# A change to a kernel

A Trainium2 kernel in raw Bass. Each change is traced through the code before it is run; then its result is given, and at the end why.

## The inputs

From the reference program:

~~~python
kernel_name = 'mk_macaron_d1_jaxref_r8_7745a9'
~~~

The reference program's inputs, by name, type and shape:

~~~text
L0_attn_x: float32 [8, 1024, 128]
L0_attn_Wq: float32 [128, 128]
L0_attn_bq: float32 [128]
L0_attn_Wk: float32 [128, 128]
L0_attn_bk: float32 [128]
L0_attn_Wv: float32 [128, 128]
L0_attn_bv: float32 [128]
L0_attn_Wo: float32 [128, 128]
L0_attn_bo: float32 [128]
L0_ffn_wqkv: float32 [2, 128, 1536]
L0_ffn_q_scale: float32 [2, 64]
L0_ffn_k_scale: float32 [2, 64]
L0_ffn_wo: float32 [2, 512, 128]
L0_ffn_ln_g: float32 [2, 128]
L0_ffn_ln_b: float32 [2, 128]
L0_ffn_w1: float32 [2, 128, 682]
L0_ffn_b1: float32 [2, 682]
L0_ffn_w2: float32 [2, 341, 128]
L0_ffn_b2: float32 [2, 128]
~~~

## The kernel

This version passes the check below. Parts that the changes do not touch are left out, as marked.

~~~python
from contextlib import ExitStack
import numpy as np
import concourse.bass as bass
from concourse import mybir
F32 = mybir.dt.float32
BF16 = mybir.dt.bfloat16
ACT = mybir.ActivationFunctionType
ALU = mybir.AluOpType
AX_X = mybir.AxisListType.X
P = 128
HEADS, DH, WIN = 8, 64, 64
INNER = HEADS * DH
HALF = P // 2
DEPTH = 2
LAYERS = 2 * DEPTH
HID = int(P * 4 * 2 / 3)
HID_CHUNKS = [(c, min(P, HID - c)) for c in range(0, HID, P)]
GROUP = 4
# ... lines 19 to 25 stand in the diff
def rotary_tables(n):
    half = np.arange(0, DH, 2, dtype=np.float32)
    inv_freq = (1.0 / (10000.0 ** (half / DH).astype(np.float64))).astype(np.float32)
    t = np.arange(n, dtype=np.float32)
    freqs = (t[:, None] * inv_freq[None, :]).astype(np.float64)
    base = ((half + 0.4 * DH) / (1.4 * DH)).astype(np.float32)
# ... lines 32 to 38 stand in the diff
    return out.astype(np.float32)
def window_masks():
    i = np.arange(P)[:, None] % WIN
# ... lines 42 to 47 left out
        self.L, self.row, self.n, self.m = L, row, n, m
class Group:
    def __init__(self, L, row, n, pairs, i):
        self.L, self.row, self.n, self.pairs, self.i = L, row, n, pairs, i
# ... lines 52 to 54 left out
def wait(engine, semaphore, value):
    if value > 0:
        engine.wait_ge(semaphore, value)
def before(t, k, times=1):
    return times * (t.n + 1 - k)
def macaron(nc, x_in, wq_in, bq_in, wk_in, bk_in, wv_in, bv_in, wo_att_in, bo_in,
            wqkv_in, qs_in, ks_in, wo_in, lng_in, lnb_in, w1_in, b1_in, w2_in, b2_in,
            rot_in, mask_in, id_in, out):
    B, N, D = x_in.shape
    MT = N // P
    NT = B * MT
    NG = NT // GROUP
# ... lines 67 to 71 left out
    with ExitStack() as ctx:
        sb = lambda n, s, dt=F32: ctx.enter_context(nc.sbuf_tensor(n, s, dt))
        sem = lambda n: ctx.enter_context(nc.semaphore(n))
        X = sb("X", [P, NT, D])
        Y = sb("Y", [P, NT, D])
        ident = sb("ident", [P, P])
        neg_half = sb("neg_half", [P, 16])
        ones_row = sb("ones_row", [1, P])
        psum = ctx.enter_context(nc.psum_tensor("psum", [P, 8 * BANK], F32))
        def bank(i, lo=0, hi=BANK, rows=slice(0, P)):
            return psum[rows, i * BANK + lo:i * BANK + hi]
        wqkv = sb("wqkv", [P, 3 * INNER])
        wo = sb("wo", [P, INNER // P, P])
# ... lines 85 to 94 left out
        sin = sb("sin", [P, MT, 2, DH])
        mask = sb("mask", [P, 2, BANK], BF16)
        ident16 = sb("ident16", [P, P], BF16)
        windows16 = sb("windows16", [P, P], BF16)
# ... lines 99 to 114 stand in the diff
            sb(n, [P, MT]) for n in ("half_even", "half_diff", "half_diff_sq", "spread", "spread_eps"))
        mean, var_eps, rstd = (sb(n, [P, 2, MT]) for n in ("mean", "var_eps", "rstd"))
        hid2 = sb("hid2", [P, 2, GCOLS])
# ... lines 118 to 120 left out
        shared = sb("shared", [P, 10 * N])
        h = shared[:, 0:3 * N].rearrange("p (i m d) -> p i m d", i=3, m=MT)
# ... lines 123 to 135 stand in the diff
        xT = qk_cos[:]
# ... lines 137 to 155 left out
        (ident_in, consts_in, consts_done, wa_in, w1_in_sem, w2_in_sem, scales_in, b1_psum, tables_ready,
# ... lines 157 to 170 stand in the diff
         vo_ready, shift_ready, ones_done, g_scores, th_half_ready, th_full_ready, mix_ready, theta_ready,
         top_ready, bias_ready, g_probs_ready, pT_psum, pT_ready, out_psum, g_rsum_ready, g_o, x_ready) = map(
            sem, """w_in wt_psum wt_ready fold_psum fold_ready xT_psum xT_ready proj_psum proj_ready vo_psum
            vo_ready shift_ready ones_done g_scores th_half_ready th_full_ready mix_ready theta_ready
# ... lines 175 to 178 left out
        heads = lambda t: t.rearrange("p (h d) -> p h d", d=DH)
        def tile_at(L, row):
            return Tile(L, row, L * NT + row, row % MT) if 0 <= row < NT else None
        def group_at(L, row):
            return Group(L, row, L * NG + row, L * NP + row // 2, row % 2) if 0 <= row < NG else None
# ... lines 184 to 187 left out
        def fills(L, g):
            return over(L) and g - NG >= -4
# ... lines 190 to 212 left out
        def pair(L, g, c):
            k = 3 * (g - two_pairs_from(L)) + c
# ... lines 215 to 228 stand in the diff
                return None
# ... lines 230 to 234 left out
        def _(sp):
# ... lines 236 to 277 left out
            def load_global():
                sp.wait_ge(pv_ready, NT * DEPTH)
                for i, t in enumerate((wq_in, wk_in, wv_in, wo_att_in)):
                    sp.dma_start(w_att[:, i, :], t).then_inc(w_in, 16)
                for i, t in enumerate((bq_in, bk_in, bv_in)):
                    sp.dma_start(bias[:, i:i + 1], t.rearrange("(p o) -> p o", o=1)).then_inc(w_in, 16)
                sp.dma_start(bo, bo_in.rearrange("(o p) -> o p", o=1)).then_inc(w_in, 16)
            def store(b):
# ... lines 286 to 292 stand in the diff
                    sp.dma_start(vprev[0:WIN, t.m % 4], lo).then_inc(vprev_ready[t.m % 4], 16)
# ... lines 294 to 315 left out
            sp.dma_start(rot[:], rot_in.rearrange("t (m p) d -> p t m d", p=P)).then_inc(consts_in, 16)
# ... lines 317 to 319 left out
            sp.dma_start(mask32, mask_in.rearrange("t p c -> p t c")).then_inc(consts_in, 16)
# ... lines 321 to 327 stand in the diff
        @block.gpsimd
# ... lines 329 to 340 stand in the diff
                wait(pool, z_ready, 2 * GROUP * (pairs - 1))
                nc.gpsimd.tensor_tensor(rstd[:, pairs % 2, :], var_eps[:, pairs % 2, :], neg_half[:, 0:MT],
                                        ALU.pow).then_inc(rstd_ready, 1)
            def normalise(T, rows):
# ... lines 345 to 350 left out
                nc.gpsimd.tensor_tensor(ln_rstd[:, q:q + n], ln_rstd[:, q:q + n], neg_half[:, 0:n],
                                        ALU.pow).then_inc(ln_root, 1)
                pool.wait_ge(ln_root, len(units))
                for i, row in enumerate(rows):
                    nc.gpsimd.tensor_scalar(Y[:, row, :], X[:, row, :], ln_moments[:, q + i, 0:1],
# ... lines 356 to 364 stand in the diff
                    deviation(L, 0)
                if s == NT - 1:
                    deviation(L, 1)
            def halves(L, g):
# ... lines 369 to 388 left out
        @block.scalar
# ... lines 390 to 406 stand in the diff
                x = x_bank(t)
                nc.scalar.copy(hT[0:HALF, t.m * P:(t.m + 1) * P], bank(x, 0, P, slice(0, HALF))).then_inc(hT_ready, 1)
# ... lines 409 to 415 stand in the diff
                wait(act, v_psum, before(t, 0))
# ... lines 417 to 423 stand in the diff
                    act.wait_ge(probsT_psum, 2 * t.n + i + 1)
                    wait(act, pv_ready, before(t, 1))
                    nc.scalar.copy(probsT[:, cols], bank(6 + i)).then_inc(probsT_ready, 1)
            def rotated(t):
                wait(act, scores_ready, before(t, 2))
                if t.row == 0 and t.L == DEPTH:
                    act.wait_ge(out_psum, NT)
                act.wait_ge(qkT_psum, 2 * t.n + 1)
                src = bank(0).rearrange("p (c n) -> p c n", n=P)
                nc.scalar.copy(kT[:, (t.m + 1) % 4, :, 0:WIN], src[:, :, WIN:P]).then_inc(kT_ready, 1)
                nc.scalar.copy(kT[:, t.m % 4, :, WIN:KT], src).then_inc(kT_ready, 1)
                act.wait_ge(qkT_psum, 2 * t.n + 2)
                nc.scalar.copy(qT[:, t.m % 2].rearrange("p c n -> p (c n)"), bank(qT_bank(t))).then_inc(qT_ready, 1)
            def normal(t):
                act.wait_ge(zT_psum, t.n + 1)
                wait(act, ag_psum, 3 * t.n)
                nc.scalar.copy(zT, bank(7 if t.row else 0)).then_inc(zT_ready, 1)
            def gated(t, c):
                size = HID_CHUNKS[c][1]
                act.wait_ge(ag_psum, 3 * t.n + c + 1)
                wait(act, hid_ready, 3 * t.n + c - 2)
                if c == 0:
                    act.wait_ge(b1_ready, 2 * t.L + 2)
# ... lines 447 to 478 stand in the diff
                gated(t, 0)
                if new:
                    tokens(new)
# ... lines 482 to 485 left out
                if new:
                    squares(new, 1)
# ... lines 488 to 494 stand in the diff
                for kind, i in first_pieces(L, g):
# ... lines 496 to 511 left out
            def global_slot(k):
                if t := query_at(k - 1):
# ... lines 514 to 519 left out
                    nc.scalar.activation(g_probs[:, q, :], theta[:, q, :], ACT.Exp, bias=bias_top[:, q:q + 1],
                                         scale=0.1).then_inc(g_probs_ready, 1)
                if t := query_at(k + 1):
# ... lines 523 to 530 left out
                    nc.scalar.activation(th_half[:, t.m % 2, :], s, ACT.Tanh, bias=shift[:, t.par, t.m, 1:2],
                                         scale=0.5).then_inc(th_half_ready, 1)
# ... lines 533 to 547 left out
        def _(dve):
# ... lines 549 to 565 left out
            def gate_biases(L):
# ... lines 567 to 570 left out
                last = HID_CHUNKS[-1][1]
# ... lines 572 to 586 left out
            def maxima(t):
                for i in range(2):
                    s = bank(3 + i).rearrange("p (h k) -> p h k", k=P)
                    wait(dve, scores_ready, before(t, 0))
                    wait(dve, probs_ready, before(t, 1, 2))
# ... lines 592 to 617 stand in the diff
                wait(dve, sum_ready, before(t, 2))
                wait(dve, qkr_ready, before(t, 2))
# ... lines 620 to 625 left out
            def keys(t):
                dve.wait_ge(sq_ready, 2 * t.n + 2)
                cos_part(t, 1)
                wait(dve, floor_ready, before(t, 1))
                nc.vector.tensor_reduce(ssq[:], sq[:].rearrange("p (h d) -> p h d", d=DH), AX_X,
# ... lines 631 to 641 stand in the diff
                dve.wait_ge(h_in[pairs % 3], 48 * (pairs // 3 + 1))
                for m in range(MT):
                    nc.vector.bn_stats(stats[:, m, :], hp[:, m, :]).then_inc(stats_ready, 1)
                dve.wait_ge(stats_ready, MT * (pairs + 1))
# ... lines 646 to 666 left out
            def product(t, c):
                size = HID_CHUNKS[c][1]
                dve.wait_ge(gate_ready, 3 * t.n + c + 1)
                wait(dve, mlp_ready, t.n - 1)
                nc.vector.scalar_tensor_tensor(
                    out=hid[c][0:size, t.i, :], in0=bank(pair(t.L, t.row, c)[0][0], rows=slice(0, size)),
                    scalar=b1g[0:size, 0, c:c + 1], in1=gate[c][0:size, :],
                    op0=ALU.add, op1=ALU.mult).then_inc(hid_ready, 1)
# ... lines 675 to 691 left out
            def residual(t):
                dve.wait_ge(mlp_ready, t.n + 1)
                y = Y[:, t.row * GROUP:(t.row + 1) * GROUP, :].rearrange("p m d -> p (m d)")
                nc.vector.tensor_tensor(y, bank(6), y, ALU.add).then_inc(y_ready, 1)
                if t.L % DEPTH == DEPTH - 1:
                    half_done(t)
            def local_slot(L, s):
# ... lines 699 to 720 stand in the diff
                    keys(t)
# ... lines 722 to 734 left out
                if s == NT - 2:
                    centre(group_at(L, 1))
                if s == NT - 1:
# ... lines 738 to 745 stand in the diff
                if u := group_at(L, g + 1):
                    centre(u)
                if u := group_at(L, g - 2):
# ... lines 749 to 842 left out
            nc.vector.memset(neg_half[:], -0.5).then_inc(consts_done, 1)
            nc.vector.memset(ones_row[:], 1.0).then_inc(consts_done, 1)
# ... lines 845 to 851 stand in the diff
            dve.wait_ge(ident_in, 16)
            nc.vector.tensor_copy(ident16[:], ident[:]).then_inc(consts_done, 1)
# ... lines 854 to 860 left out
            residual(group_at(LAYERS - 1, NG - 2))
            residual(group_at(LAYERS - 1, NG - 1))
        @block.tensor
# ... lines 864 to 872 stand in the diff
                        last = nc.tensor.matmul(bank(7, col, col + 1, slice(0, size)),
# ... lines 874 to 907 stand in the diff
                    last = nc.tensor.transpose(bank(7 if t.row else 0, k * P, (k + 1) * P), z[:, t.i, k, :], ident[:])
                last.then_inc(zT_psum, 1)
            def combine(t):
                if t.row == 0:
                    pe.wait_ge(w2_in_sem, 16 * 4 * (t.L + 1))
                pe.wait_ge(hid_ready, 3 * t.n + 3)
                if t.row:
                    pe.wait_ge(y_ready, t.n)
                for k in range(GROUP):
                    for c, (lo, size) in enumerate(HID_CHUNKS):
                        rows = size if c < NC - 1 else size + 1
                        last = nc.tensor.matmul(bank(6, k * P, (k + 1) * P),
                                                hid[c][0:rows, t.i, k * P:(k + 1) * P], w2[0:rows, c, :],
                                                start=(c == 0), stop=(c == NC - 1))
                last.then_inc(mlp_ready, 1)
# ... lines 923 to 929 stand in the diff
                    pe.wait_ge(pT_ready, 2 * NT)
                elif t.row == 0:
                    wait(pe, hid_ready, 3 * NG * t.L)
# ... lines 933 to 941 left out
                for hh in range(4):
                    for i in range(2):
# ... lines 944 to 948 left out
                        last = nc.tensor.matmul(bank(3 + i, hh * P, (hh + 1) * P, slice(WIN, P)), q[:, WIN:P],
                                                k[:, WIN:KT], start=False, stop=True, skip_group_check=True)
                last.then_inc(scores_ready, 1)
            def tokens_transpose(t):
                if t.L % DEPTH == 0:
# ... lines 954 to 963 stand in the diff
                    wait(pe, rot_ready, before(t, 1, 6))
                elif t.L == DEPTH:
                    pe.wait_ge(theta_ready, NT - 1)
# ... lines 967 to 997 stand in the diff
                    pe.wait_ge(wa_in, 32 * (t.L + 1))
                wait(pe, hT_ready, before(t, 0, 2))
                if i == 1:
# ... lines 1001 to 1008 stand in the diff
                    wait(pe, rot_ready, before(t, 1, 6))
                nc.tensor.matmul(bank(i), hT[:, t.m * P:(t.m + 1) * P], wqkv[:, i * INNER:(i + 1) * INNER],
# ... lines 1011 to 1052 stand in the diff
                if u := tile_at(t.L, t.row + 2):
                    pe.wait_ge(rot_ready, 6 * u.n + 3)
# ... lines 1055 to 1061 stand in the diff
                last.then_inc(qkT_psum, 1)
# ... lines 1063 to 1072 stand in the diff
                last.then_inc(qkT_psum, 1)
            def local_slot(L, s):
                tile = lambda d: tile_at(L, s + d)
                if s < 0:
                    if t := tile(4):
# ... lines 1078 to 1135 stand in the diff
                t = group_at(L, g)
                new = tile_at(L + 1, g - NG + 4) if fills(L, g) else None
# ... lines 1138 to 1144 left out
                if new:
                    project_qk(new, 0)
                gates(t, 2)
                if new:
# ... lines 1149 to 1155 stand in the diff
                combine(group_at(L, g - 1))
                if fills(L, g) and (u := tile_at(L + 1, g - NG + 2)):
                    keys_transpose(u)
                    queries_transpose(u)
            def prepare(n, kind, i):
                par, b = n % 2, piece_bank(n)
                if kind == "w" and i == 0:
                    pe.wait_ge(w_in, 16 * 8)
                    pe.wait_ge(hid_ready, 3 * (NG * (DEPTH - 1) + two_pairs_from(DEPTH - 1)))
                    for j in range(3):
                        last = nc.tensor.transpose(bank(0, j * P, (j + 1) * P), w_att[:, j, :], ident[:])
# ... lines 1167 to 1176 left out
                elif kind == "x":
# ... lines 1178 to 1184 left out
                    for m in range(4 * i, 4 * i + 4):
                        last = nc.tensor.transpose(bank(b, (m % 4) * P, (m % 4 + 1) * P), Y[:, MT * n + m, :], ident[:])
# ... lines 1187 to 1271 left out
~~~

## The check

Each version is built for the chip and then run in the instruction-level simulator with its race detector on. The run must end, and the outputs must be finite and agree with the reference within bounds. A version can fail by a data race, a semaphore race, a deadlock, NaN or inf, wrong values, a read of memory that it has not written, or a refusal by the build. The simulator fills memory that was never written with NaN and refuses most reads of bytes that still belong to an earlier tile.

## Change 1, to the kernel above

~~~diff
--- before.py
+++ after.py
@@ -19,7 +19,7 @@
 GCOLS = GROUP * P
 QK_SCALE = 8.0
 MASKED = -1e30
-HD1 = DH + 1
+NORM_SCALE = 256.0
 BANK = 512
 KT = WIN + P
 VU = P + 3
@@ -32,7 +32,7 @@
     power = (t - n // 2) / float(WIN // 2)
     scale = base[None, :].astype(np.float64) ** power[:, None].astype(np.float64)
     cos, sin = np.cos(freqs), np.sin(freqs)
-    q, k = QK_SCALE * scale, 1.0 / scale
+    q, k = NORM_SCALE * QK_SCALE * scale, NORM_SCALE / scale
     pair = lambda a, b: np.concatenate([a, b], axis=-1)
     out = np.stack([pair(cos * q, cos * q), pair(cos * k, cos * k),
                     pair(-sin * q, sin * q), pair(-sin * k, sin * k)])
@@ -99,16 +99,21 @@
         hT = sb("hT", [P, MT * P + 1])
         sq = sb("sq", [P, 2 * INNER])
         ssq = sb("ssq", [P, 16])
-        ssq_floor = sb("ssq_floor", [P, 16])
-        rnorm = sb("rnorm", [P, 16])
+        ssq_floor = sb("ssq_floor", [P, 2, 16])
+        least = sb("least", [P, 16])
+        log_ssq = sb("log_ssq", [P, 16])
+        rough = sb("rough", [P, 2, 16])
+        step = sb("step", [P, 3, 16])
+        rnorm = sb("rnorm", [P, 2, 16])
         qk_cos = sb("qk_cos", [P, 2, 2 * INNER])
         qk_sin = sb("qk_sin", [P, 2, 2 * INNER])
         qkr = sb("qkr", [P, 2 * INNER])
         qT = sb("qT", [P, 2, 4, P])
         kT = sb("kT", [P, 4, 4, KT])
-        v = sb("v", [P, 4, HEADS, HD1])
-        vprev = sb("vprev", [P, 4, HEADS, HD1])
+        v = sb("v", [P, 4, HEADS, DH])
+        vprev = sb("vprev", [P, 4, HEADS, DH])
         neg_max = sb("neg_max", [P, HEADS])
+        total_probs = sb("total_probs", [P, HEADS])
         rsum = sb("rsum", [P, HEADS])
         stats = sb("stats", [P, MT, 6])
         half_even, half_diff, half_diff_sq, spread, spread_eps = (
@@ -123,13 +128,12 @@
         z = shared[:, 3 * N:4 * N].rearrange("p (i k d) -> p i k d", i=2, k=GROUP)
         zT = shared[:, 4 * N:4 * N + GCOLS]
         gate2 = shared[:, 4 * N + GCOLS:5 * N]
-        o = shared[:, 5 * N:5 * N + INNER]
         oT = shared[:, 5 * N + INNER:6 * N]
         probsT = shared[:, 6 * N:7 * N]
-        probs = shared[:, 7 * N:8 * N]
+        probs = [shared[:, 7 * N:8 * N], shared[:, 9 * N:10 * N]]
         hid01 = shared[:, 8 * N:10 * N].rearrange("p (i c n) -> p i c n", i=2, c=2)
-        mask32 = probs.rearrange("p (t c) -> p t c", t=2)
-        gate = [probs[:, 0:GCOLS], probs[:, GCOLS:2 * GCOLS], gate2]
+        mask32 = probs[0].rearrange("p (t c) -> p t c", t=2)
+        gate = [probs[0][:, 0:GCOLS], probs[0][:, GCOLS:2 * GCOLS], gate2]
         hid = [hid01[:, :, 0, :], hid01[:, :, 1, :], hid2[:]]
         two = lambda lo: shared[:, lo * N:(lo + 2) * N].rearrange("p (i n) -> p i n", i=2)
         th_half, th_full, theta, g_probs, g_probsT = (two(2 * i) for i in range(5))
@@ -157,14 +161,14 @@
          w1g_ready, b1_ready, staged_T, hT_ready, qk_psum, v_psum, sq_ready, v_ready, ssq_ready, floor_ready,
          rnorm_ready, rot_ready, sum_ready, qkr_ready, qkT_psum, qT_ready, kT_ready,
          scores_ready, max_ready, probs_ready, probsT_psum, probsT_ready,
-         pv_ready, rsum_ready, o_ready, oT_psum, oT_ready, attn_ready, x1_ready,
+         pv_ready, total_ready, rsum_ready, share_ready, log_ready, rough_ready, step_ready, oT_ready, attn_ready, x1_ready,
          stats_ready, var_ready, eps_ready, rstd_ready, z_ready, zT_psum, zT_ready, ag_psum,
          gate_ready, hid_ready, mlp_ready, y_ready, half_ready, zero_row,
          ln_stat, ln_var, ln_eps, ln_root, ln_ready, stored) = map(sem, """ident_in consts_in consts_done wa_in
          w1_in_sem w2_in_sem scales_in b1_psum tables_ready w1g_ready b1_ready staged_T hT_ready qk_psum v_psum
          sq_ready v_ready ssq_ready floor_ready rnorm_ready rot_ready sum_ready qkr_ready
          qkT_psum qT_ready kT_ready scores_ready max_ready probs_ready probsT_psum probsT_ready
-         pv_ready rsum_ready o_ready oT_psum oT_ready attn_ready x1_ready stats_ready
+         pv_ready total_ready rsum_ready share_ready log_ready rough_ready step_ready oT_ready attn_ready x1_ready stats_ready
          var_ready eps_ready rstd_ready z_ready zT_psum zT_ready ag_psum gate_ready hid_ready
          mlp_ready y_ready half_ready zero_row ln_stat ln_var ln_eps ln_root ln_ready stored""".split())
         (w_in, wt_psum, wt_ready, fold_psum, fold_ready, xT_psum, xT_ready, proj_psum, proj_ready, vo_psum,
@@ -215,14 +219,16 @@
             if k >= 0:
                 return ((2, 3), (4, 5))[k % 2], 3 if k < 2 else 2
             if g == 0:
-                return ((0, 1), (4, 6), (0, 1))[c], None
+                return ((0, 1), (4, 3), (0, 1))[c], None
             return ((2, 3), (4, 5), (0, 1))[c], 3
         def x_bank(t):
             return 1 if t.L and t.row < 5 else 6
         def v_bank(t):
-            return 0 if t.L and t.row < 3 else 5
+            return 0 if t.L and t.row < 2 else 7
         def qT_bank(t):
             return 1 if t.L and t.row < 2 else 2
+        def refined(t):
+            return t.L * (NT - 4) + t.row - 4
         def norm_units(L, s):
             lo = 2 * (s + 4) + 6
             if L % DEPTH:
@@ -286,7 +292,7 @@
                 sp.wait_ge(half_ready, NG + 2 * (b + 1))
                 sp.dma_start(out_rows[b], X[:, b * MT:(b + 1) * MT, :]).then_inc(stored, 16)
             def local_slot(L, s):
-                if t := tile_at(L, s + 3):
+                if t := tile_at(L, s + 2):
                     wait(sp, v_ready, before(t, 0))
                     sp.dma_start(vprev[WIN:P, t.m % 4], v[0:WIN, t.m % 4]).then_inc(vprev_ready[t.m % 4], 16)
                     lo = v[WIN:P, (t.m - 1) % 4] if t.m else v[0:WIN, 0]
@@ -321,7 +327,6 @@
             load_gates(0)
             for b in range(2, B):
                 load_rows(b)
-            sp.wait_ge(consts_done, 3)
             program(local_slot, mlp_slot, global_slot)
             store(B - 1)
             sp.wait_ge(stored, 16 * B)
@@ -329,12 +334,32 @@
         def _(pool):
             def root(t):
                 wait(pool, floor_ready, before(t, 0))
-                wait(pool, qkr_ready, before(t, 1))
-                nc.gpsimd.tensor_tensor(rnorm[:], ssq_floor[:], neg_half[:], ALU.pow).then_inc(rnorm_ready, 1)
+                wait(pool, qkr_ready, before(t, 2))
+                nc.gpsimd.tensor_tensor(rnorm[:, t.m % 2, :], ssq_floor[:, t.m % 2, :], neg_half[:],
+                                        ALU.pow).then_inc(rnorm_ready, 1)
+            def refine(t):
+                i, r = refined(t), rough[:, t.m % 2, :]
+                pool.wait_ge(rough_ready, i + 1)
+                nc.gpsimd.tensor_tensor(step[:, 0, :], r, r, ALU.mult).then_inc(step_ready, 1)
+                pool.wait_ge(step_ready, 3 * i + 1)
+                nc.gpsimd.tensor_tensor(step[:, 1, :], step[:, 0, :], ssq_floor[:, t.m % 2, :],
+                                        ALU.mult).then_inc(step_ready, 1)
+                pool.wait_ge(step_ready, 3 * i + 2)
+                nc.gpsimd.tensor_scalar(step[:, 2, :], step[:, 1, :], -0.5, 1.5, ALU.mult,
+                                        ALU.add).then_inc(step_ready, 1)
+                pool.wait_ge(step_ready, 3 * i + 3)
+                wait(pool, qkr_ready, before(t, 2))
+                nc.gpsimd.tensor_tensor(rnorm[:, t.m % 2, :], r, step[:, 2, :], ALU.mult).then_inc(rnorm_ready, 1)
             def total(t):
                 wait(pool, rot_ready, before(t, 0, 6))
                 both = qk_cos[:, t.m % 2, :]
                 nc.gpsimd.tensor_tensor(both, both, qk_sin[:, t.m % 2, :], ALU.add).then_inc(sum_ready, 1)
+            def shares(t):
+                wait(pool, rsum_ready, before(t, 0))
+                for i in range(2):
+                    part = probs[t.m % 2][:, i * BANK:(i + 1) * BANK].rearrange("p (h k) -> p h k", k=P)
+                    nc.gpsimd.tensor_tensor(part, part, rsum[:, 4 * i:4 * i + 4].unsqueeze(2).to_broadcast([P, 4, P]),
+                                            ALU.mult).then_inc(share_ready, 1)
             def deviation(L, p):
                 pairs = L * NP + p
                 wait(pool, eps_ready, pairs + 1)
@@ -356,9 +381,14 @@
                                             ln_rstd[:, q + i:q + i + 1], ALU.subtract, ALU.mult).then_inc(ln_ready, 1)
             units = []
             def local_slot(L, s):
-                if t := tile_at(L, s + 4):
+                if s < 0 and (t := tile_at(L, s + 4)):
                     root(t)
                     total(t)
+                if s >= 1 and (t := tile_at(L, s + 3)):
+                    total(t)
+                    refine(t)
+                if t := tile_at(L, s):
+                    shares(t)
                 if rows := norm_units(L, s):
                     normalise(2 * NT * (L // DEPTH) + rows[0], rows)
                 if s == NT - 3:
@@ -390,17 +420,26 @@
         def _(act):
             def exponents(t, i):
                 act.wait_ge(max_ready, 2 * t.n + i + 1)
-                wait(act, probsT_psum, before(t, 1, 2))
+                wait(act, probsT_psum, before(t, 2, 2))
                 if t.row == 0 and t.L == DEPTH:
                     act.wait_ge(out_psum, NT)
                 for c in range(4 * i, 4 * i + 4):
-                    last = nc.scalar.activation(probs[:, c * P:(c + 1) * P], bank(3 + i, (c % 4) * P, (c % 4 + 1) * P),
+                    last = nc.scalar.activation(probs[t.m % 2][:, c * P:(c + 1) * P],
+                                                bank(3 + i, (c % 4) * P, (c % 4 + 1) * P),
                                                 ACT.Exp, bias=neg_max[:, c:c + 1])
                 last.then_inc(probs_ready, 1)
             def squares(t, i):
                 act.wait_ge(qk_psum, 2 * t.n + i + 1)
                 wait(act, ssq_ready, before(t, 1))
-                nc.scalar.activation(sq[:, i * INNER:(i + 1) * INNER], bank(i), ACT.Square).then_inc(sq_ready, 1)
+                nc.scalar.activation(sq[:, i * INNER:(i + 1) * INNER], bank(i), ACT.Square,
+                                     scale=NORM_SCALE).then_inc(sq_ready, 1)
+            def rough_root(t):
+                i = refined(t)
+                wait(act, floor_ready, before(t, 0))
+                nc.scalar.activation(log_ssq[:], ssq_floor[:, t.m % 2, :], ACT.Ln).then_inc(log_ready, 1)
+                act.wait_ge(log_ready, i + 1)
+                wait(act, rnorm_ready, before(t, 2))
+                nc.scalar.activation(rough[:, t.m % 2, :], log_ssq[:], ACT.Exp, scale=-0.5).then_inc(rough_ready, 1)
             def tokens(t):
                 wait(act, staged_T, before(t, 0))
                 wait(act, v_psum, before(t, MT - 1))
@@ -409,7 +448,7 @@
                 nc.scalar.copy(hT[HALF:P, t.m * P + 1:(t.m + 1) * P + 1],
                                bank(x, 0, P, slice(HALF, P))).then_inc(hT_ready, 1)
             def outputs(t):
-                wait(act, oT_psum, before(t, 0))
+                wait(act, pv_ready, before(t, 0))
                 wait(act, attn_ready, before(t, 1))
                 nc.scalar.copy(oT, bank(5)).then_inc(oT_ready, 1)
             def values(t):
@@ -417,7 +456,7 @@
                 wait(act, pv_ready, before(t, 4))
                 if u := tile_at(t.L, t.row - 3):
                     act.wait_ge(vprev_ready[u.m % 4], 32 * (u.n // 4 + 1))
-                nc.scalar.copy(v[:, t.m % 4, :, 0:DH], heads(bank(v_bank(t)))).then_inc(v_ready, 1)
+                nc.scalar.copy(v[:, t.m % 4], heads(bank(v_bank(t)))).then_inc(v_ready, 1)
             def weights(t):
                 for i in range(2):
                     cols = slice(i * BANK, (i + 1) * BANK)
@@ -447,32 +486,39 @@
                 nc.scalar.activation(gate[c][0:size, :], bank(pair(t.L, t.row, c)[0][1], rows=slice(0, size)),
                                      ACT.Gelu, bias=b1g[0:size, 1, c:c + 1]).then_inc(gate_ready, 1)
             def local_slot(L, s):
+                if s == 0:
+                    nc.scalar.preload_act_table_set("natural_log_exp_and_others")
+                if s <= 0 and (t := tile_at(L, s + 4)):
+                    tokens(t)
+                if s >= 0 and (t := tile_at(L, s + 2)):
+                    values(t)
                 if t := tile_at(L, s + 4):
-                    tokens(t)
-                if t := tile_at(L, s - 2):
-                    outputs(t)
+                    squares(t, 0)
+                if t := tile_at(L, s):
+                    exponents(t, 0)
+                    exponents(t, 1)
                 if s == NT:
                     gated(group_at(L, 0), 0)
                     gated(group_at(L, 0), 1)
+                if t := tile_at(L, s - 1):
+                    weights(t)
+                if s >= 0 and (t := tile_at(L, s + 5)):
+                    tokens(t)
+                if t := tile_at(L, s + 4):
+                    squares(t, 1)
+                if s < 0 and (t := tile_at(L, s + 2)):
+                    values(t)
+                if t := tile_at(L, s + 2):
+                    rotated(t)
+                if t := tile_at(L, s - 1):
+                    outputs(t)
+                if s >= 1 and (t := tile_at(L, s + 3)):
+                    rough_root(t)
+                if s == NT - 2:
+                    normal(group_at(L, 0))
                 if s == NT + 1:
                     gated(group_at(L, 0), 2)
                     normal(group_at(L, 1))
-                if t := tile_at(L, s):
-                    exponents(t, 0)
-                if t := tile_at(L, s + 4):
-                    squares(t, 0)
-                if t := tile_at(L, s):
-                    exponents(t, 1)
-                if t := tile_at(L, s + 3):
-                    values(t)
-                if t := tile_at(L, s + 4):
-                    squares(t, 1)
-                if t := tile_at(L, s):
-                    weights(t)
-                if t := tile_at(L, s + 2):
-                    rotated(t)
-                if s == NT - 2:
-                    normal(group_at(L, 0))
             def mlp_slot(L, g):
                 t = group_at(L, g)
                 new = tile_at(L + 1, g - NG + 4) if fills(L, g) else None
@@ -488,7 +534,7 @@
                 if u := group_at(L, g + 1):
                     normal(u)
                 if fills(L, g):
-                    if u := tile_at(L + 1, g - NG + 3):
+                    if u := tile_at(L + 1, g - NG + 2):
                         values(u)
                     if u := tile_at(L + 1, g - NG + 2):
                         rotated(u)
@@ -592,26 +638,20 @@
                     nc.vector.tensor_reduce(neg_max[:, 4 * i:4 * i + 4], s, AX_X, ALU.max,
                                             negate=True).then_inc(max_ready, 1)
             def sums(t):
-                wait(dve, pv_ready, before(t, 0))
-                wait(dve, o_ready, before(t, 1, 2))
-                for i, bk in enumerate((7, 2)):
-                    pv = bank(bk, 0, 4 * HD1).rearrange("p (h d) -> p h d", d=HD1)
-                    nc.vector.reciprocal(rsum[:, 4 * i:4 * i + 4], pv[:, :, DH]).then_inc(rsum_ready, 1)
-            def shares(t):
-                dve.wait_ge(rsum_ready, 2 * t.n + 2)
-                wait(dve, oT_psum, before(t, 1))
-                for i, bk in enumerate((7, 2)):
-                    pv = bank(bk, 0, 4 * HD1).rearrange("p (h d) -> p h d", d=HD1)
-                    nc.vector.tensor_tensor(
-                        heads(o)[:, 4 * i:4 * i + 4, :], pv[:, :, 0:DH],
-                        rsum[:, 4 * i:4 * i + 4].unsqueeze(2).to_broadcast([P, 4, DH]),
-                        ALU.mult).then_inc(o_ready, 1)
+                for i in range(2):
+                    part = probs[t.m % 2][:, i * BANK:(i + 1) * BANK].rearrange("p (h k) -> p h k", k=P)
+                    dve.wait_ge(probs_ready, 2 * t.n + i + 1)
+                    nc.vector.tensor_reduce(total_probs[:, 4 * i:4 * i + 4], part, AX_X, ALU.add).then_inc(total_ready, 1)
+            def inverse_sums(t):
+                dve.wait_ge(total_ready, 2 * t.n + 2)
+                wait(dve, share_ready, before(t, 1, 2))
+                nc.vector.reciprocal(rsum[:], total_probs[:]).then_inc(rsum_ready, 1)
             def norms(t):
                 wait(dve, rnorm_ready, before(t, 0))
                 wait(dve, sum_ready, before(t, 0))
                 wait(dve, qkT_psum, before(t, 1, 2))
                 nc.vector.tensor_tensor(heads(qkr[:]), heads(qk_cos[:, t.m % 2, :]),
-                                        rnorm[:].unsqueeze(2).to_broadcast([P, 16, DH]),
+                                        rnorm[:, t.m % 2, :].unsqueeze(2).to_broadcast([P, 16, DH]),
                                         ALU.mult).then_inc(qkr_ready, 1)
             def queries(t):
                 dve.wait_ge(sq_ready, 2 * t.n + 1)
@@ -631,11 +671,11 @@
                                         ALU.add).then_inc(ssq_ready, 1)
                 sin_part(t, 1)
                 wait(dve, ssq_ready, before(t, 0))
-                wait(dve, rnorm_ready, before(t, 1))
-                nc.vector.tensor_scalar_max(ssq_floor[:], ssq[:], 1e-24).then_inc(floor_ready, 1)
+                wait(dve, rnorm_ready, before(t, 2))
+                nc.vector.tensor_tensor(ssq_floor[:, t.m % 2, :], ssq[:], least[:], ALU.max).then_inc(floor_ready, 1)
             def add_heads(t):
                 wait(dve, attn_ready, before(t, 0))
-                nc.vector.tensor_tensor(Y[:, t.row, :], bank(3, 0, P), Y[:, t.row, :], ALU.add).then_inc(x1_ready, 1)
+                nc.vector.tensor_tensor(Y[:, t.row, :], bank(2, 0, P), Y[:, t.row, :], ALU.add).then_inc(x1_ready, 1)
             def statistics(L, p):
                 pairs = L * NP + p
                 hp, q = h[:, pairs % 3], pairs % 2
@@ -699,22 +739,20 @@
                 if s == 0 and L % DEPTH:
                     residual(group_at(L - 1, NG - 2))
                     residual(group_at(L - 1, NG - 1))
-                if s == NT + 1:
-                    product(group_at(L, 0), 1)
                 if t := tile_at(L, s):
                     maxima(t)
-                if t := tile_at(L, s - 1):
-                    sums(t)
                 if s == NT - 2:
                     centre(group_at(L, 0))
                 if t := tile_at(L, s + 2):
                     norms(t)
-                if t := tile_at(L, s - 1):
-                    shares(t)
                 if t := tile_at(L, s + 4):
                     queries(t)
-                if t := tile_at(L, s - 2):
+                if t := tile_at(L, s):
+                    sums(t)
+                if s <= NT and (t := tile_at(L, s - 2)):
                     add_heads(t)
+                if t := tile_at(L, s):
+                    inverse_sums(t)
                 if s == 0:
                     gate_biases(L)
                 if t := tile_at(L, s + 4):
@@ -738,8 +776,10 @@
                     statistics(L, 1)
                 if s == NT:
                     product(group_at(L, 0), 0)
+                    product(group_at(L, 0), 1)
                 if s == NT + 1:
                     product(group_at(L, 0), 2)
+                    add_heads(tile_at(L, s - 2))
             def mlp_slot(L, g):
                 t = group_at(L, g)
                 new = tile_at(L + 1, g - NG + 4) if fills(L, g) else None
@@ -845,7 +885,7 @@
             dve.wait_ge(loaded[0], 16)
             for lo in (0, 2, 4):
                 moments(lo, range(lo, lo + 2))
-            nc.vector.memset(v[:, :, :, DH:HD1], 1.0).then_inc(consts_done, 1)
+            nc.vector.memset(least[:], NORM_SCALE ** 2 * 1e-24).then_inc(consts_done, 1)
             nc.vector.memset(hT[HALF:P, 0:1], 0.0).then_inc(consts_done, 1)
             nc.vector.memset(h[0:1, :, 0, HALF:P], 0.0).then_inc(consts_done, 1)
             nc.vector.memset(hid2[:], 1.0).then_inc(consts_done, 1)
@@ -864,9 +904,7 @@
         def _(pe):
             def gate_offsets(L):
                 pe.wait_ge(w1_in_sem, 16 * 9 * (L + 1))
-                wait(pe, zT_ready, NG * L)
-                if L == DEPTH:
-                    pe.wait_ge(vo_ready, 3 * B)
+                pe.wait_ge(v_ready, L * NT + 3)
                 for half in range(2):
                     for c, (lo, size) in enumerate(HID_CHUNKS):
                         col = half * 3 + c
@@ -874,34 +912,39 @@
                                                 w1[:, half * HID + lo:half * HID + lo + size], lnb[:, 0:1],
                                                 start=True, stop=True)
                 last.then_inc(b1_psum, 1)
-            def gates(t, c):
+            def gates(t, c, halves=(0, 1)):
                 banks, lag = pair(t.L, t.row, c)
                 lo, size = HID_CHUNKS[c]
                 if c == 0:
                     pe.wait_ge(zT_ready, t.n + 1)
-                if t.row == 0 and c == 0:
+                if 0 not in halves:
+                    pass
+                elif t.row == 0 and c == 0:
                     pe.wait_ge(w1g_ready, t.L + 1)
                     pe.wait_ge(rot_ready, 6 * NT * (t.L + 1))
                 elif t.row == 0 and c == 1:
                     pe.wait_ge(probs_ready, 2 * NT * (t.L + 1))
-                    pe.wait_ge(probsT_ready, 2 * NT * (t.L + 1) - 1)
                 elif t.row == 0:
                     pe.wait_ge(hid_ready, 3 * t.n + 1)
+                elif t.row == 1 and c == 0:
+                    pe.wait_ge(hid_ready, 3 * (t.n - 1) + 2)
+                    pe.wait_ge(x1_ready, NT * (t.L + 1))
                 else:
                     pe.wait_ge(hid_ready, 3 * t.n + c + 1 - lag)
-                if t.row == 1 and c == 0:
-                    pe.wait_ge(x1_ready, NT * (t.L + 1))
-                for half in range(2):
+                if t.row == 1 and c == 1:
+                    pe.wait_ge(oT_ready, NT * (t.L + 1))
+                for half in halves:
                     last = nc.tensor.matmul(bank(banks[half], rows=slice(0, size)),
                                             w1g[:, half * HID + lo:half * HID + lo + size], zT,
                                             start=True, stop=True)
-                last.then_inc(ag_psum, 1)
+                if 1 in halves:
+                    last.then_inc(ag_psum, 1)
             def normal_transpose(t):
                 pe.wait_ge(z_ready, GROUP * (t.n + 1))
                 if t.row == 0:
                     pe.wait_ge(kT_ready, 2 * NT * (t.L + 1))
                 elif t.row == 1:
-                    pe.wait_ge(o_ready, 2 * NT * (t.L + 1))
+                    pe.wait_ge(probsT_ready, 2 * NT * (t.L + 1))
                 else:
                     pe.wait_ge(zT_ready, t.n)
                 for k in range(GROUP):
@@ -923,7 +966,6 @@
             def scores(t):
                 wait(pe, qT_ready, before(t, 0))
                 wait(pe, kT_ready, before(t, 0, 2))
-                wait(pe, x1_ready, before(t, 3))
                 wait(pe, probs_ready, before(t, 1, 2))
                 if t.row == 0 and t.L == DEPTH:
                     pe.wait_ge(theta_ready, NT)
@@ -954,10 +996,14 @@
                     pe.wait_ge(ln_ready, 2 * NT * (t.L // DEPTH) + t.row + 1)
                 else:
                     pe.wait_ge(y_ready, (t.L - 1) * NG + t.row // GROUP + 1)
-                if x_bank(t) == 6 and t.row < 5:
+                if x_bank(t) == 6 and t.row < 6:
                     wait(pe, hT_ready, before(t, 1, 2))
+                    if t.L == DEPTH and t.row == 5:
+                        pe.wait_ge(g_o, NT)
+                    elif t.row == 5:
+                        wait(pe, y_ready, NG * t.L)
                 elif x_bank(t) == 6:
-                    wait(pe, probsT_ready, 2 * (t.n - 5) + 1)
+                    wait(pe, probsT_ready, 2 * (t.n - 6) + 1)
                 elif u := tile_at(t.L, t.row - 3):
                     wait(pe, qT_ready, before(u, 0))
                 elif t.row:
@@ -967,31 +1013,18 @@
                 else:
                     wait(pe, hid_ready, 3 * (t.L * NG - 4))
                 nc.tensor.transpose(bank(x_bank(t), 0, P), Y[:, t.row, :], ident[:]).then_inc(staged_T, 1)
-            def heads_transpose(t):
-                wait(pe, o_ready, before(t, 0, 2))
-                if u := tile_at(t.L, t.row + 4):
-                    wait(pe, v_ready, before(u, 0))
-                else:
-                    wait(pe, oT_ready, before(t, 1))
-                for c in range(INNER // P):
-                    last = nc.tensor.transpose(bank(5, c * P, (c + 1) * P), o[:, c * P:(c + 1) * P], ident[:])
-                last.then_inc(oT_psum, 1)
             def weigh_values(t):
                 pe.wait_ge(vprev_ready[t.m % 4], 32 * (t.n // 4 + 1))
-                if u := tile_at(t.L, t.row + 2):
-                    wait(pe, qT_ready, before(u, 0))
-                wait(pe, o_ready, before(t, 1, 2))
+                wait(pe, oT_ready, before(t, 1))
                 pe.wait_ge(probsT_ready, 2 * t.n + 2)
-                for h in range(HEADS):
-                    at_h = (h % 2) * BANK + (h // 2) * P
-                    col = (h % 4) * HD1
-                    bk = (7, 2)[h // 4]
-                    nc.tensor.matmul(bank(bk, col, col + HD1, slice(WIN, P)),
-                                     probsT[:, at_h + WIN:at_h + P], v[:, t.m % 4, h, :],
-                                     start=True, stop=True)
-                    last = nc.tensor.matmul(bank(bk, col, col + HD1, slice(0, WIN)),
-                                            probsT[:, at_h:at_h + WIN], vprev[:, t.m % 4, h, :],
-                                            start=True, stop=True)
+                for hh in range(HEADS // 2):
+                    for w, keys in enumerate((vprev, v)):
+                        for i in range(2):
+                            at = i * BANK + hh * P + w * WIN
+                            last = nc.tensor.matmul(bank(5, hh * P + w * WIN, hh * P + (w + 1) * WIN,
+                                                         slice(DH * i, DH * i + DH)),
+                                                    keys[:, t.m % 4, 2 * hh + i, :], probsT[:, at:at + WIN],
+                                                    start=True, stop=True)
                 last.then_inc(pv_ready, 1)
             def project_qk(t, i):
                 if t.row == 0 and i == 0:
@@ -1001,8 +1034,6 @@
                     wait(pe, rot_ready, before(t, 1, 6))
                 elif u := tile_at(t.L, t.row - 3):
                     wait(pe, kT_ready, before(u, 0, 2))
-                elif t.row == 2 and t.L:
-                    wait(pe, v_ready, t.n - 1)
                 elif t.row == 0 and t.L == DEPTH:
                     pe.wait_ge(theta_ready, NT - 1)
                 else:
@@ -1011,42 +1042,39 @@
                                  start=True, stop=True).then_inc(qk_psum, 1)
             def project_v(t):
                 if v_bank(t) == 0:
-                    wait(pe, rot_ready, 6 * (t.n + 1) + 3)
-                elif u := tile_at(t.L, t.row - 5):
-                    wait(pe, oT_ready, before(u, 0))
+                    wait(pe, rot_ready, 6 * (t.n + 2) + 3)
+                elif u := tile_at(t.L, t.row - 4):
+                    wait(pe, probsT_ready, before(u, 0, 2))
+                elif t.row == 3:
+                    pe.wait_ge(b1_ready, 2 * t.L + 2)
+                elif t.L:
+                    wait(pe, zT_ready, NG * t.L)
+                    if t.L == DEPTH:
+                        pe.wait_ge(vo_ready, 3 * B)
                 else:
                     wait(pe, v_ready, before(t, 1))
                 nc.tensor.matmul(bank(v_bank(t)), hT[:, t.m * P:(t.m + 1) * P], wqkv[:, 2 * INNER:3 * INNER],
                                  start=True, stop=True).then_inc(v_psum, 1)
             def project_out(t):
                 wait(pe, oT_ready, before(t, 0))
-                if u := tile_at(t.L, t.row + 2):
-                    pe.wait_ge(probs_ready, 2 * u.n + 1)
+                if u := tile_at(t.L, t.row + 3):
+                    wait(pe, qT_ready, before(u, 0))
                 else:
                     wait(pe, x1_ready, before(t, 1))
                 for c in range(INNER // P):
-                    last = nc.tensor.matmul(bank(3, 0, P), oT[:, c * P:(c + 1) * P], wo[:, c, :],
+                    last = nc.tensor.matmul(bank(2, 0, P), oT[:, c * P:(c + 1) * P], wo[:, c, :],
                                             start=(c == 0), stop=(c == INNER // P - 1))
                 last.then_inc(attn_ready, 1)
             def weights_transpose(t, i):
-                pe.wait_ge(probs_ready, 2 * t.n + i + 1)
+                pe.wait_ge(share_ready, 2 * t.n + i + 1)
                 wait(pe, probsT_ready, before(t, 1, 2))
-                if t.row == 0:
-                    if i == 0 and t.L == DEPTH:
-                        pe.wait_ge(g_o, NT)
-                    elif i == 0 and t.L:
-                        wait(pe, y_ready, NG * t.L)
-                    elif i == 0:
-                        pe.wait_ge(hT_ready, before(tile_at(t.L, 4), 0, 2))
-                    else:
-                        pe.wait_ge(b1_ready, 2 * t.L + 2)
-                elif i == 1:
-                    wait(pe, o_ready, before(t, 1, 2))
-                elif u := tile_at(t.L, t.row + 4):
+                if i == 1 and (u := tile_at(t.L, t.row + 3)):
+                    wait(pe, v_ready, before(u, 0))
+                elif i == 0 and (u := tile_at(t.L, t.row + 5)):
                     wait(pe, hT_ready, before(u, 0, 2))
                 for c in range(4 * i, 4 * i + 4):
                     last = nc.tensor.transpose(bank(6 + i, (c % 4) * P, (c % 4 + 1) * P),
-                                               probs[:, c * P:(c + 1) * P], ident[:])
+                                               probs[t.m % 2][:, c * P:(c + 1) * P], ident[:])
                 last.then_inc(probsT_psum, 1)
             def keys_transpose(t):
                 wait(pe, qkr_ready, before(t, 0))
@@ -1055,7 +1083,7 @@
                 else:
                     wait(pe, kT_ready, before(t, 1, 2))
                 if t.row < 2 and t.L:
-                    pe.wait_ge(v_ready, t.n + 2)
+                    pe.wait_ge(v_ready, t.n + 1)
                 for c in range(4):
                     last = nc.tensor.transpose(bank(0, c * P, (c + 1) * P),
                                                qkr[:, INNER + c * P:INNER + (c + 1) * P], ident[:])
@@ -1063,10 +1091,10 @@
             def queries_transpose(t):
                 if t.row < 2 and t.L:
                     pe.wait_ge(rot_ready, 6 * (t.n + 3))
-                elif t.row < 3:
+                elif t.row < 4:
                     wait(pe, qT_ready, before(t, 1))
-                elif u := tile_at(t.L, t.row - 3):
-                    wait(pe, o_ready, before(u, 0, 2))
+                elif u := tile_at(t.L, t.row - 4):
+                    wait(pe, x1_ready, before(u, 0))
                 for c in range(4):
                     last = nc.tensor.transpose(bank(qT_bank(t), c * P, (c + 1) * P),
                                                qkr[:, c * P:(c + 1) * P], ident[:])
@@ -1078,58 +1106,50 @@
                         tokens_transpose(t)
                         project_qk(t, 0)
                         project_qk(t, 1)
-                    if t := tile(3):
+                    if t := tile(2):
                         project_v(t)
+                        keys_transpose(t)
+                        queries_transpose(t)
+                elif s < NT:
+                    if s == 0:
+                        tokens_transpose(tile(4))
+                        if L % DEPTH:
+                            combine(group_at(L - 1, NG - 1))
+                        if L == 0:
+                            pe.wait_ge(consts_done, 10)
+                    if t := tile(2):
+                        project_v(t)
+                    scores(tile(0))
+                    if t := tile(4):
+                        project_qk(t, 0)
+                        project_qk(t, 1)
+                    if t := tile(-2):
+                        project_out(t)
+                    if s == 0:
+                        gate_offsets(L)
+                    if t := tile(-1):
+                        weights_transpose(t, 0)
+                        weights_transpose(t, 1)
+                    if t := tile(5):
+                        tokens_transpose(t)
                     if t := tile(2):
                         keys_transpose(t)
                         queries_transpose(t)
-                elif s == 0:
-                    tokens_transpose(tile(4))
-                    if L % DEPTH:
-                        combine(group_at(L - 1, NG - 1))
-                    project_qk(tile(4), 0)
-                    if L == 0:
-                        pe.wait_ge(consts_done, 10)
-                    scores(tile(0))
-                    project_v(tile(3))
-                    project_qk(tile(4), 1)
-                    gate_offsets(L)
-                    weights_transpose(tile(0), 0)
-                    weights_transpose(tile(0), 1)
-                    keys_transpose(tile(2))
-                    queries_transpose(tile(2))
-                elif s < NT:
-                    scores(tile(0))
-                    if t := tile(4):
-                        tokens_transpose(t)
-                    if t := tile(-2):
-                        heads_transpose(t)
-                    weigh_values(tile(-1))
-                    if t := tile(4):
-                        project_qk(t, 0)
-                    if t := tile(3):
-                        project_v(t)
-                    if t := tile(4):
-                        project_qk(t, 1)
-                    if t := tile(-2):
-                        project_out(t)
-                    weights_transpose(tile(0), 0)
-                    weights_transpose(tile(0), 1)
-                    if t := tile(2):
-                        keys_transpose(t)
-                        queries_transpose(t)
+                    if t := tile(-1):
+                        weigh_values(t)
                     if s == NT - 2:
                         normal_transpose(group_at(L, 0))
                     if s == NT - 1:
                         gates(group_at(L, 0), 0)
                 elif s == NT:
-                    heads_transpose(tile(-2))
+                    project_out(tile(-2))
                     gates(group_at(L, 0), 1)
+                    weights_transpose(tile(-1), 0)
+                    weights_transpose(tile(-1), 1)
+                    gates(group_at(L, 0), 2, halves=(0,))
                     weigh_values(tile(-1))
-                    project_out(tile(-2))
+                    gates(group_at(L, 0), 2, halves=(1,))
                 else:
-                    heads_transpose(tile(-2))
-                    gates(group_at(L, 0), 2)
                     normal_transpose(group_at(L, 1))
                     project_out(tile(-2))
             def mlp_slot(L, g):
@@ -1149,7 +1169,7 @@
                     project_qk(new, 1)
                 if u := group_at(L, g + 1):
                     normal_transpose(u)
-                if fills(L, g) and (u := tile_at(L + 1, g - NG + 3)):
+                if fills(L, g) and (u := tile_at(L + 1, g - NG + 2)):
                     project_v(u)
                 if len(pieces) > 1:
                     prepare(0, *pieces[1])
~~~

### Trace

1. Hunks in diff order.
 - Constants and tables: `HD1` goes, `NORM_SCALE` 256 enters both rotary factors.
 - SBUF: two-slot `ssq_floor`, `rnorm` and `rough`; new `least`, `log_ssq`, `step`, `total_probs`; `v` and `vprev` lose the ones column.
 - Shared area: `o` goes; `probs[1]` is 9N:10N; gates and `mask32` use `probs[0]`.
 - Semaphores: `o_ready` and `oT_psum` go; five are added.
 - Banks: group 0's c=1 pair is (4,3), v uses 7, attention output uses 2, transposed PV uses 5.
 - SP: vprev runs at s+2; the `consts_done` wait goes.
 - Pool: `refine`, in-place `shares`. ACT: `rough_root`, reordered slot. DVE: row sums, reciprocal. PE: new slot order and waits.

2. Scaling. Is the factor cancelled? `scale=NORM_SCALE` gives sq = 65536·x², so rnorm is 1/(256·|x|); the tables carry 256 for q and for k. The floor becomes 65536·1e-24, about 6.6e-20. Its Ln is about -44, the rough root about 3.9e9, and r²·floor about 1, so `1.5 - 0.5*...` stays finite. One Newton step refines the table-based root.

3. Who writes `least` before the floor reads it? Its memset replaces the `v` memset and keeps one `consts_done` increment. The floor on DVE first waits for `ssq_ready`, incremented by a much later DVE instruction. The removed SP wait protected the ones column, which no longer exists.

4. Root counts. `root` serves rows 0–3, `refine` rows 4 upward; `refined(t)` = L(NT-4)+row-4 starts at 0 and continues across layers. Row 4: DVE floor at slot 0, ACT `rough_root` and pool `refine` at slot 1, `norms(4)` at slot 2. Slot reuse: the floor waits `rnorm_ready, before(t, 2)`, rough waits the same, and rnorm waits `qkr_ready, before(t, 2)`. Each covers the tile two back.

5. Same-engine reuse. `step[:, 0]` is rewritten after `step_ready` 3i+2 of the previous tile was already awaited. For `step[:, 2]`, the wait on this tile's step counts follows the previous rnorm write on the Pool queue; each Q7 core reads and writes its own 16 partitions. For `log_ssq`, ACT's `rotated` in between waits through PE and DVE on a `squares` issued after the earlier Exp. `total_probs` is rewritten after `probs_ready`, which follows `max_ready` of a DVE instruction behind the earlier reciprocal. All ordered.

6. Softmax. `sums` reduces chunk i into columns 4i, `shares` multiplies the same chunk, and `weights_transpose` waits `share_ready` 2n+i+1. Exponents for tile n wait `probsT_psum` 2(n-1), so the transposes of tile n-2, the same slot, are done. Pool touches only SBUF here.

7. Does `probs[1]` collide with `hid01` i=1? Both are 9N:10N. Group 1's product needs group 1's gates, issued on PE after the transposes of tile NT-1. In the other direction, tile 1 of the next layer needs its scores, issued after `combine` of the last group; TensorE matmuls complete in program order. In `probs[0]`, gate 0 follows `gates(0,0)` at slot NT-1, behind the transposes of tile NT-2, the last even tile. The `hid_ready` wait in `scores` covers the next layer, except at `L == DEPTH`, where `scores` waits `theta_ready` and `pT_ready` instead.

8. PV orientation. Head 2hh+i sits in probsT at i·512+hh·128; w=0 takes vprev and w=1 takes v, as before. The output [64 d, 64 queries] lands at partitions 64i, columns hh·128+w·64, which is exactly the old transposed `o` chunk hh. K is 128, and output starts 0 and 64 are legal column positions. Every matmul starts and stops alone, so the Trainium skill's warning that `first_mm` clears bits across the bank harms no open sum.

9. Bank 7. Row 2 (L>0) waits `zT_ready` and, at DEPTH, `vo_ready`; gate offsets then wait three evacuations by `v_ready` L·NT+3. Row 3 waits `b1_ready`; row 4 onward waits probsT of row-4. `weights_transpose(0,1)` at slot 1 waits v of row 3, whose ACT copy comes before `weights`. Group 1's zT waits for all probsT.

10. Bank 6. Row 5 waits `hT_ready` of row 4, plus `y_ready` NG·L or `g_o`. `weights_transpose(0,0)` waits hT of row 5; row 6 waits probsT 2(n-6)+1, row 0's first half. Closed through the last tile, where the probsT wait alone remains.

11. Bank 2. `project_out(0)` at slot 2 waits qT of row 3, copied at slot 1. `queries_transpose(4)` later in that slot waits x1 of row 0, added by DVE in the same slot. At the tail, x1 of the previous tile suffices, since the final qT was already awaited by tile NT-4. Bank 5 is guarded by `oT_ready, before(t, 1)`.

12. Group 0 at the tail. Pair (4,3) waits all `probs_ready`; c=2 reuses banks 0,1 after `hid_ready` 3n+1. The split call increments `ag_psum` only with half 1, so counts remain 1, 2, 3. Group 1 c=0 waits two products (banks 4,3 read) and all x1 (bank 2); c=1 also waits `oT_ready`.

13. Early rows of the next layer. `project_v(u)`, u = row g-NG+2, uses bank 0 after rot 6(n+2)+3, the q part of the tile just projected; keys then wait `v_ready` n+1. The removed row-2 v wait had guarded v(0), which now comes after `project_qk(2,0)`. Row 3 waits kT of row 0, behind v(0).

14. Is there a cycle in a middle slot s? PE needs v bank from probsT(s-2), scores, then shares(s-1) from pool slot s-1. Pool at s waits on `rough_root(s+3)` at ACT's end, behind `outputs(s-1)`, which needs `weigh_values(s-1)` and `keys_transpose(s+2)`. These need norms(s+2) and queries(s+4) on DVE; norms needs refine(s+2) from pool slot s-1. Nothing there needs shares(s). At slot NT, `gates(0,1)` precedes the transposes and ACT runs `gated(0,1)` before `weights`. No cycle.

15. V reuse. values(s+2) waits pv of s-2 and vprev of row s-1, issued by SP at slot s-3. Whether SP's MLP slot reaches the same `local_slot` is in omitted lines, so the deciding lines for rows 0 and 1 are left out.

16. The table set name is one the Trainium skill lists as holding both exp and ln. The builder's preload method is not shown. SBUF grows by about 352 bytes per partition.

17. The riskiest new access is the next layer's write of `probs[1]` over group NG-1's hidden rows, closed by `combine` preceding the later scores on PE. No fault emerged from the printed lines; a pass is forecast, with omitted SP and builder behaviour as the remaining risk.

Verdict before the run: it passes the check (chance of passing: 77 in 100).

### Result

The version passed the check. It also gave the right result on a Trainium2 chip.

## Why change 1 passed

A near version produced NaN or inf:

~~~text
NonfiniteError: stats has 1009 nonfinite elements, 98.53515625%
~~~

From that version to this one:

~~~diff
--- before.py
+++ after.py
@@ -676,5 +676,5 @@
             def add_heads(t):
                 wait(dve, attn_ready, before(t, 0))
-                nc.vector.tensor_tensor(Y[:, t.row, :], bank(3, 0, P), Y[:, t.row, :], ALU.add).then_inc(x1_ready, 1)
+                nc.vector.tensor_tensor(Y[:, t.row, :], bank(2, 0, P), Y[:, t.row, :], ALU.add).then_inc(x1_ready, 1)
             def statistics(L, p):
                 pairs = L * NP + p
~~~

The easiest place to break is the move of the attention output from bank 3 to bank 2. Writer, reader and waits must all move.

In the passing version `project_out` writes `bank(2, 0, P)` and `add_heads` waits `attn_ready` for that tile, then reads `bank(2, 0, P)`. The bank's next users are ordered:
- `queries_transpose` waits `wait(pe, x1_ready, before(u, 0))` for the tile four rows back;
- `project_out` waits qT of row+3 or, at the end, the previous `x1_ready`;
- group 1 waits `x1_ready` NT * (t.L + 1).

The near version differs only in the reader: `bank(3, 0, P)`. The `attn_ready` wait still passed, but bank 3 holds scores in the attention slots, so scores were added to `Y`. `scores` also no longer waits on `x1_ready`, which is sound only once nobody reads bank 3 for this.

The message names `stats`, with 1009 nonfinite of 1024 elements (98.53515625%). Likely cause: `MASKED = -1e30` scores entered `Y`, and the squares formed by a later `bn_stats` overflow fp32. The lines that add the mask are left out, so this link is an inference.

The rule comes from the code: a semaphore orders an instruction, not the bank it names.

The trace in hindsight. Step 11 decided the bank: it set the writers and readers of bank 2 in order, though it did not quote the operand of `add_heads`. Step 17 ranked `probs[1]` as riskiest; the near version broke at the bank 2 read instead.

Step 5's reason for `log_ssq`, "on a `squares` issued after the earlier Exp", holds for every refined tile but the last. `rotated` waits `qkT_psum` 2n+2, `queries_transpose` waits `x1_ready`, and DVE runs `add_heads` after `queries`, which waits that slot's `squares`. When the Ln of tile NT-1 is due, at slot NT-4, no `squares` is left in the slot, so there the stated reason is missing. A second guard covers that slot too: it runs from `rotated` through `norms` and `rnorm_ready` to `refine`, which waits `rough_ready`, incremented by the earlier Exp. The conclusion stands.

The SBUF growth of 352 bytes recounts. Step 15 rested on left-out SP lines and step 16 on an unseen builder; the pass settles both for this kernel, and the chip run gave the right result.

To carry over. When a matmul result moves to another PSUM bank, check that the reader's operand moved with the writer's, and that the waits of both the old and the new bank's users follow; the completion semaphore does not catch a reader left on the old bank.
